# A change to a kernel

A Trainium2 kernel in Tile for eight cores. Each change is traced through the code before it is run; then its result is given, and at the end why.

## The inputs

From the reference program:

~~~python
kernel_name = 'mk_adj_resnorm_d2_adj_r2_d65467'
_drawn_inputs = setup_float32
def setup_float32(seed: int=0):
    np.random.seed(seed)
    _w = jnp.asarray
    def _rec_inputs():
        import jax
        import jax.numpy as jnp
        _gk = jax.random.key(0)
        x = -0.000929 + 1 * jax.random.normal(jax.random.fold_in(_gk, 1), (8192, 64), jnp.float32)
        _a = jax.random.bernoulli(jax.random.fold_in(_gk, 2), 0.000976562, (8192, 8192))
        _a = jnp.logical_or(_a, jnp.swapaxes(_a, -1, -2))
        _a = jnp.logical_or(_a, jnp.eye(8192, dtype=bool))
        _af = _a.astype(jnp.float32)
        _af = _af * jax.random.uniform(jax.random.fold_in(_gk, 3), (8192, 8192), jnp.float32, 0.05, 1)
        adj = _af
        return (x, adj)
    x, adj = _rec_inputs()
    def _L0_gnn_setup():
        import jax, jax.numpy as jnp
        import numpy as np
        N = 8192
        IN_C = 64
        OUT_C = 64
        key = jax.random.key(0)
        k1, k2, k3 = jax.random.split(key, 3)
        x = jax.random.normal(k1, (N, IN_C), dtype=jnp.float32)
        adj = jax.random.uniform(k2, (N, N), dtype=jnp.float32)
        scale = jnp.sqrt(6.0 / (IN_C + OUT_C))
        weight = jax.random.uniform(k3, (IN_C, OUT_C), dtype=jnp.float32, minval=-scale, maxval=scale)
        return {'x': x, 'adj': adj, 'weight': weight}
    _L0_gnn_all = _L0_gnn_setup()
    _L0_gnn_in = {k: v for k, v in _L0_gnn_all.items() if k in ('weight',)}
    del _L0_gnn_all
    def _L1_gnn_setup():
        import jax, jax.numpy as jnp
        import numpy as np
        N = 8192
        IN_C = 64
        OUT_C = 64
        key = jax.random.key(0)
        k1, k2, k3 = jax.random.split(key, 3)
        g_data = jax.random.normal(k1, (N, IN_C), dtype=jnp.float32)
        g_adj = jax.random.uniform(k2, (N, N), dtype=jnp.float32)
        bound = 1.44 * np.sqrt(6.0 / (IN_C + OUT_C))
        W = jax.random.uniform(k3, (IN_C, OUT_C), dtype=jnp.float32, minval=-bound, maxval=bound)
        return {'g_data': g_data, 'g_adj': g_adj, 'W': W}
    _L1_gnn_all = _L1_gnn_setup()
    _L1_gnn_in = {k: v for k, v in _L1_gnn_all.items() if k in ('W',)}
    del _L1_gnn_all
    return {'x': x, 'adj': adj, 'L0_gnn_weight': _L0_gnn_in['weight'], 'L1_gnn_W': _L1_gnn_in['W']}
def setup_float32(seed=0):
    import zlib
    import numpy as np
    out = dict(_drawn_inputs(seed))
    spreads = {}
    factors = {}
    for name, (base, spread) in spreads.items():
        noise = np.random.default_rng([zlib.crc32(name.encode()), seed]).standard_normal(out[name].shape)
        drawn = base * np.exp(spread * noise) if base else spread * noise
        out[name] = jnp.asarray(drawn.astype(out[name].dtype))
    for name, factor in factors.items():
        out[name] = (out[name] * factor).astype(out[name].dtype)
    return out
def setup_inputs():
    return {k: jnp.asarray(v).astype(jnp.bfloat16) for k, v in setup_float32(0).items()}
~~~

## The kernel

This version passes the check below.

~~~python
import concourse.bass as bass
import concourse.tile as tile
from concourse import mybir
from concourse.libnrt import CoreAddress
from concourse.replica_groups import get_dma_mask_from_physical, logical_to_physical_core_id
BF = mybir.dt.bfloat16
F32 = mybir.dt.float32
ALU = mybir.AluOpType
ACT = mybir.ActivationFunctionType
ENG = mybir.EngineType
N, C, P, NCORE, G = 8192, 64, 128, 8, 8
ROWS = N // NCORE
EPS = 1e-5
def input_shard_spec():
    return {"adj": (("core_a", "core_b", "hbm"), None)}
def kernel(tc, ins, outs):
    nc = tc.nc
    x, adj, w0, w1 = ins["x"], ins["adj"], ins["L0_gnn_weight"], ins["L1_gnn_W"]
    out = outs[0]
    groups = [list(range(NCORE))]
    with (
        tc.sbuf_pool(name="big", bufs=1) as big,
        tc.sbuf_pool(name="stage", bufs=6) as stage,
        tc.sbuf_pool(name="small", bufs=2) as small,
        tc.psum_pool(name="pacc", bufs=1) as pacc,
        tc.psum_pool(name="pz", bufs=2) as pz,
        tc.psum_pool(name="pw", bufs=2) as pw,
        tc.collective(
            replica_groups=groups,
            shared_outs=[
                (U := big.tile([P, NCORE, G, C], BF, name="U"))[:],
                (OUT := big.tile([P, NCORE, G, C], BF, name="OUT"))[:],
            ],
            sems=G + 3,
        ) as cc,
    ):
        T = [big.tile([P, 4, 32, P, 2], BF, name=f"T{h}") for h in range(2)]
        V = big.tile([P, NCORE, G, C + 1], BF, name="V")
        xown = big.tile([P, G, C + 1], BF, name="xown")
        uown = big.tile([P, G, C], BF, name="uown")
        oown = big.tile([P, G, C], BF, name="oown")
        ub = big.tile([P, 2, P], BF, name="ub")
        x1p = big.tile([P, G, C], F32, name="x1p")
        x1 = big.tile([P, G, C], F32, name="x1")
        dinv = big.tile([P, G], F32, name="dinv")
        ident = big.tile([P, P], BF, name="ident")
        w0d = big.tile([P, P], BF, name="w0d")
        w1d = big.tile([P, C], BF, name="w1d")
        epst = big.tile([P, 1], F32, name="epst")
        acc = [pacc.tile([P, 8, C], F32, name=f"acc{q}") for q in range(4)]
        xst = T[1][:, 3, 0:16].rearrange("p k r s -> p (k r s)").rearrange("p (R e) -> p R e", R=NCORE)
        for i in range(2):
            nc.sync.dma_start(
                out=xst[:, 4 * i : 4 * i + 4],
                in_=x[i * (N // 2) : (i + 1) * (N // 2), :].rearrange("(R p g) c -> p R (g c)", R=4, g=G),
            )
        nc.vector.memset(w0d[:], 0.0)
        nc.vector.memset(w1d[C:P], 0.0)
        nc.vector.memset(ub[:, :, C:P], 0.0)
        nc.vector.memset(epst[:], EPS)
        nc.gpsimd.dma_start(out=w0d[0:C, 0:C], in_=w0[:, :])
        nc.gpsimd.dma_start(out=w0d[C:P, C:P], in_=w0[:, :])
        nc.gpsimd.dma_start(out=w1d[0:C], in_=w1[:, :])
        pid = nc.gpsimd.partition_id()
        nc.gpsimd.memset(ident[:], 0.0)
        nc.vector.memset(OUT[:], 0.0)
        nc.gpsimd.affine_select(
            out=ident[:], in_=ident[:], compare_op=ALU.not_equal, fill=1.0, base=0,
            pattern=[[-1, P]], channel_multiplier=1,
        )
        nc.gpsimd.memset(V[:, :, :, C : C + 1], 1.0)
        nc.gpsimd.memset(xown[:, :, C : C + 1], 1.0)
        nc.gpsimd.tensor_copy(
            out=xown[:, :, 0:C], in_=xst[:, bass.ds(pid, 1), :].rearrange("p o (g c) -> p (o g) c", g=G)
        )
        av = adj[:, :].rearrange("(t r g) (B a f) -> g t a r B f", t=4, g=G, B=NCORE, a=4)
        def load_rows(g, t):
            st = stage.tile([P, NCORE, 256], BF, name="st")
            for a in range(4):
                nc.sync.dma_start(out=st[32 * a : 32 * a + 32], in_=av[g, t, a])
            nc.vector.transpose(
                T[g // 4][:, g % 4, :, 32 * t : 32 * t + 32, :].rearrange("p k r s -> p k (r s)").bitcast(F32),
                st[:].rearrange("p B f -> p (B f)").bitcast(F32).rearrange("p (B q b) -> p B b q", q=32, b=4),
            )
        ct = {}
        def cols_dma(g, B, side):
            if B // 2 not in ct:
                ct[B // 2] = stage.tile([P, 2, 4, 256], BF, name="st")
            for a in range(4):
                soft = a == 3 or (a == 2 and B % 2 == 1)
                if soft == side:
                    (nc.gpsimd if soft else nc.sync).dma_start(
                        out=ct[B // 2][32 * a : 32 * a + 32, B % 2],
                        in_=av[g, :, a, :, B].rearrange("t r f -> r t f"),
                    )
        def cols_turn(g, B):
            nc.vector.transpose(
                T[g // 4][:, g % 4, 4 * B : 4 * B + 4].rearrange("p k i s -> p k (i s)").bitcast(F32)
                .rearrange("p k (t r) -> p t k r", t=4),
                ct[B // 2][:, B % 2].rearrange("p t f -> p (t f)").bitcast(F32)
                .rearrange("p (t q b) -> p t b q", q=32, b=4),
            )
        xTt = {}
        def vb_in(q):
            pt = pw.tile([P, 4, P], BF, name="pw")
            xv = xst[:, q].rearrange("p (k e) -> p k e", e=P)
            for k in range(4):
                nc.tensor.transpose(pt[:, k, :], xv[:, k, :], ident[:])
            xTt[q] = small.tile([P, 4, P], BF, name="xT")
            nc.scalar.copy(out=xTt[q][:], in_=pt[:])
        def vb_out(q):
            pv = acc[q % 4]
            for k in range(4):
                nc.tensor.matmul(pv[:, 2 * k : 2 * k + 2, :], xTt[q][:, k, :], w0d[:], start=True, stop=True)
            nc.scalar.copy(out=V[:, q, :, 0:C], in_=pv[:])
        zt = {}
        def l0(g, b0=0, b1=NCORE):
            if b0 == 0:
                zt[g] = pz.tile([P, 512], F32, name="z")
                nc.tensor.matmul(zt[g][:, 0 : C + 1], ident[:], xown[:, g, :], start=True, stop=False)
            for R in range(b0, b1):
                for gk in range(G):
                    nc.tensor.matmul(
                        zt[g][:, 0 : C + 1], T[g // 4][:, g % 4, R * 4 + gk // 2, :, gk % 2], V[:, R, gk, :],
                        start=False, stop=(R == NCORE - 1 and gk == G - 1),
                    )
        lnt = {}
        def ln_a(g):
            z = zt[g]
            st6 = small.tile([P, 6], F32, name="st6")
            mv = small.tile([P, 2], F32, name="mv")
            rs = small.tile([P, 2], F32, name="rs")
            m1 = small.tile([P, 1], F32, name="m1")
            sc = small.tile([P, 1], F32, name="sc")
            lnt[g] = (mv, rs, m1, sc)
            nc.vector.bn_stats(out=st6[:], in_=z[:, 0:C])
            nc.vector.tensor_scalar(out=rs[:, 1:2], in0=z[:, C : C + 1], scalar1=1e-30, scalar2=None, op0=ALU.max)
            nc.vector.bn_aggr(out=mv[:], in_=st6[:])
            nc.scalar.activation(out=rs[:, 1:2], in_=rs[:, 1:2], func=ACT.Sqrt)
            nc.scalar.activation(out=rs[:, 0:1], in_=mv[:, 1:2], func=ACT.Sqrt, bias=epst[:])
            nc.vector.tensor_scalar(out=m1[:], in0=z[:, C : C + 1], scalar1=0.0, scalar2=None, op0=ALU.is_gt)
            if g == G - 1:
                nc.vector.tensor_scalar(
                    out=ub[:, g % 2, 0:C], in0=z[:, 0:C], scalar1=mv[:, 0:1], scalar2=None, op0=ALU.subtract
                )
        def ln_b(g):
            mv, rs, m1, sc = lnt[g]
            z = zt[g]
            nb = small.tile([P, 1], F32, name="nb")
            nc.vector.reciprocal(out=rs[:], in_=rs[:])
            if g == G - 1:
                nc.vector.tensor_scalar(
                    out=sc[:], in0=rs[:, 0:1], scalar1=rs[:, 1:2], scalar2=m1[:], op0=ALU.mult, op1=ALU.mult
                )
            nc.vector.tensor_tensor(out=dinv[:, g : g + 1], in0=rs[:, 1:2], in1=m1[:], op=ALU.mult)
            if g < G - 1:
                nc.vector.tensor_scalar(
                    out=nb[:], in0=mv[:, 0:1], scalar1=rs[:, 0:1], scalar2=-1.0, op0=ALU.mult, op1=ALU.mult
                )
                nc.scalar.activation(out=x1[:, g, :], in_=z[:, 0:C], func=ACT.Identity, bias=nb[:], scale=rs[:, 0:1])
                nc.scalar.activation(
                    out=ub[:, g % 2, 0:C], in_=x1[:, g, :], func=ACT.Identity, scale=dinv[:, g : g + 1]
                )
        def resid(g):
            if g == G - 1:
                mv, rs = lnt[g][0:2]
                nc.vector.tensor_scalar(
                    out=x1[:, g, :], in0=zt[g][:, 0:C], scalar1=mv[:, 0:1], scalar2=rs[:, 0:1],
                    op0=ALU.subtract, op1=ALU.mult,
                )
            nc.gpsimd.tensor_scalar(
                out=x1p[:, g, :], in0=uown[:, g, :], scalar1=dinv[:, g : g + 1], scalar2=None, op0=ALU.mult
            )
            nc.gpsimd.tensor_tensor(out=x1p[:, g, :], in0=x1p[:, g, :], in1=x1[:, g, :], op=ALU.add)
        def broadcast(dst, src, sem):
            inc = cc.remote_dma_broadcast_einops(
                dst.rearrange("p R g c -> p R (g c)"), src.rearrange("p g c -> p (g c)"),
                remote_sem=sem, repeat="R p f -> S p R f",
            )
            cc.wait_inc(sem, inc, acquire=[dst])
        uTt = {}
        def exchange_in(g):
            pt = pw.tile([P, P], BF, name="pw")
            uTt[g] = small.tile([P, P], BF, name="uT")
            nc.tensor.transpose(pt[:], ub[:, g % 2, :], ident[:])
            nc.scalar.copy(out=uTt[g][:], in_=pt[:])
        def exchange_out(g):
            pv = pw.tile([P, P], F32, name="pw")
            nc.tensor.matmul(pv[:, 0:C], uTt[g][:], w1d[:], start=True, stop=True)
            if g == G - 1:
                nc.scalar.activation(out=uown[:, g, :], in_=pv[:, 0:C], func=ACT.Identity, scale=lnt[g][3][:])
            else:
                nc.scalar.copy(out=uown[:, g, :], in_=pv[:, 0:C])
            broadcast(U[:, :, g : g + 1, :], uown[:, g : g + 1, :], cc.sems[g])
            resid(g)
        started = set()
        def l1(rows, cols, Rs=range(NCORE)):
            for gr in rows:
                q = gr // 2
                for R in Rs:
                    for g in cols:
                        nc.tensor.matmul(
                            acc[q][:, gr % 2, :],
                            T[gr // 4][:, gr % 4, R * 4 + g // 2, :, g % 2],
                            U[:, R, g, :],
                            start=q not in started, stop=False, skip_group_check=True,
                        )
                        started.add(q)
        yf = big.tile([P, G, C], F32, name="yf")
        st6f = big.tile([P, G, 6], F32, name="st6f")
        mvf = big.tile([P, G, 2], F32, name="mvf")
        rsf = big.tile([P, G, 1], F32, name="rsf")
        nmf = big.tile([P, G, 1], F32, name="nmf")
        def fin_y(gs, dve):
            for g in gs:
                o = acc[g // 2][:, g % 2, :]
                if dve:
                    nc.vector.scalar_tensor_tensor(
                        out=yf[:, g, :], in0=o, scalar=dinv[:, g : g + 1], in1=x1p[:, g, :], op0=ALU.mult, op1=ALU.add
                    )
                else:
                    nc.scalar.activation(out=yf[:, g, :], in_=o, func=ACT.Identity, scale=dinv[:, g : g + 1])
                    nc.gpsimd.tensor_tensor(out=yf[:, g, :], in0=yf[:, g, :], in1=x1p[:, g, :], op=ALU.add)
        def fin_stats(gs):
            for g in gs:
                nc.vector.bn_stats(out=st6f[:, g, :], in_=yf[:, g, :])
        def fin_var(g0, g1):
            for g in range(g0, g1):
                nc.vector.bn_aggr(out=mvf[:, g, :], in_=st6f[:, g, :])
            nc.scalar.activation(out=rsf[:, g0:g1], in_=mvf[:, g0:g1, 1:2], func=ACT.Sqrt, bias=epst[:])
        def fin_norm(g0, g1, who):
            nc.vector.reciprocal(out=rsf[:, g0:g1], in_=rsf[:, g0:g1])
            if "A" in who:
                nc.vector.scalar_tensor_tensor(
                    out=nmf[:, g0:g1], in0=mvf[:, g0:g1, 0:1], scalar=-1.0, in1=rsf[:, g0:g1],
                    op0=ALU.mult, op1=ALU.mult,
                )
            for g, w in zip(range(g0, g1), who):
                if w == "A":
                    nc.scalar.activation(
                        out=oown[:, g, :], in_=yf[:, g, :], func=ACT.Identity, bias=nmf[:, g, :], scale=rsf[:, g, :]
                    )
                else:
                    (nc.vector if w == "V" else nc.gpsimd).tensor_scalar(
                        out=oown[:, g, :], in0=yf[:, g, :], scalar1=mvf[:, g, 0:1], scalar2=rsf[:, g, :],
                        op0=ALU.subtract, op1=ALU.mult,
                    )
        half = [slice(0, 4), slice(4, 8)]
        sends = [slice(0, 4), slice(4, 6), slice(6, 8)]
        def gather_out():
            for arm in tc.SwitchCoreId([ENG.Pool], n=512):
                rank = arm.logical % NCORE
                chip = [
                    logical_to_physical_core_id(arm.logical - rank + r, arm.node_id_4) for r in range(NCORE)
                ]
                if rank:
                    to = CoreAddress.from_physical(chip[0])
                    for i, gs in enumerate(sends):
                        cc.remote_dma(
                            OUT[:, rank, gs, :].rearrange("p g c -> p (g c)"),
                            oown[:, gs, :].rearrange("p g c -> p (g c)"),
                            remote_sem=cc.sems[G + i], pid=to.pnc, routing_id=to.rid,
                            dma_engine_mask=get_dma_mask_from_physical(arm.pa.phys, chip[0]),
                        )
                else:
                    inc = sum(get_dma_mask_from_physical(c, chip[0]).bit_count() for c in chip[1:])
                    for i, gs in enumerate(sends):
                        cc.wait_inc(cc.sems[G + i], inc, acquire=[OUT[:, 1:, gs, :]])
        def store_out():
            ov = out[:, :].rearrange("(R p g) c -> p R g c", R=NCORE, g=G)
            for gs in half:
                nc.sync.dma_start(
                    out=ov[:, 0, gs, :].rearrange("p g c -> p (g c)"), in_=oown[:, gs, :].rearrange("p g c -> p (g c)")
                )
            for gs in half:
                nc.sync.dma_start(
                    out=ov[:, 1:, gs, :].rearrange("p R g c -> p R (g c)"),
                    in_=OUT[:, 1:, gs, :].rearrange("p R g c -> p R (g c)"),
                )
        with tc.manual_schedule(engines={ENG.PE, ENG.DVE, ENG.SP, ENG.Pool, ENG.Activation}):
            for g in range(G - 1):
                for t in range(4):
                    load_rows(g, t)
                    if g == 0:
                        vb_in(2 * t)
                        if t:
                            vb_out(2 * t - 1)
                        vb_in(2 * t + 1)
                        vb_out(2 * t)
                        if t == 3:
                            vb_out(7)
                    if g and t == (2 if g < 3 else 1):
                        ln_a(g - 1)
                    if g >= 3 and t == 2:
                        ln_b(g - 1)
                    if g == 6 and t == 1:
                        cols_dma(7, 0, True)
                        cols_dma(7, 1, True)
                    if g == 6 and t == 3:
                        for B in range(2, NCORE):
                            cols_dma(7, B, True)
                if g and g < 3:
                    ln_b(g - 1)
                l0(g, 0, 4)
                if g:
                    exchange_in(g - 1)
                l0(g, 4, 6)
                if g:
                    exchange_out(g - 1)
                l0(g, 6, 8)
                if 2 <= g < 6:
                    if g == 2:
                        l1([0, 1], [0])
                    l1([g], range(g - 1))
                    l1(range(g + 1), [g - 1])
            for B in range(NCORE):
                cols_dma(7, B, False)
            for B in range(4):
                cols_turn(7, B)
            l0(7, 0, 3)
            ln_a(6)
            l1([6], range(5))
            l0(7, 3, 4)
            cols_turn(7, 4)
            ln_b(6)
            l0(7, 4, 5)
            l1([0, 1], [5])
            exchange_in(6)
            l1([2, 3], [5])
            exchange_out(6)
            for B in range(5, 8):
                cols_turn(7, B)
                l0(7, B, B + 1)
            ln_a(7)
            ln_b(7)
            l1(range(4, 7), [5])
            l1([7], [0])
            exchange_in(7)
            l1([7], [1, 2])
            exchange_out(7)
            l1([7], [3])
            l1(range(4), [6])
            l1([7], [4])
            l1(range(4), [7])
            l1([4, 5], [6])
            l1([4, 5], [7])
            l1([7], [5])
            l1([6, 7], [6])
            l1([6, 7], [7])
            fin_y([0, 1], False)
            fin_y([2, 3], True)
            fin_stats([2, 3, 0, 1])
            fin_y([4, 5], False)
            fin_var(0, 4)
            fin_norm(0, 4, "VPAA")
            fin_stats([4, 5])
            fin_var(4, 6)
            fin_y([6, 7], True)
            fin_stats([6, 7])
            fin_var(6, 8)
            fin_norm(4, 6, "VA")
            fin_norm(6, 8, "VV")
        gather_out()
        store_out()
~~~

## The check

Each version is built for the chip and then run in the instruction-level simulator with its race detector on. The run must end, and the outputs must be finite and agree with the reference within bounds. A version can fail by a data race, a semaphore race, a deadlock, NaN or inf, wrong values, a read of memory that it has not written, or a refusal by the build. The simulator fills memory that was never written with NaN and refuses most reads of bytes that still belong to an earlier tile. Tile gives a tile its slot at its first write; tiles of one tag take their slots in the order in which the code first writes them, while other ready work may be reordered; a deadlock over slots is found when the kernel is built.

## Change 1, to the kernel above

~~~diff
--- before.py
+++ after.py
@@ -227,9 +227,10 @@
         def fin_var(g0, g1):
             for g in range(g0, g1):
                 nc.vector.bn_aggr(out=mvf[:, g, :], in_=st6f[:, g, :])
-            nc.scalar.activation(out=rsf[:, g0:g1], in_=mvf[:, g0:g1, 1:2], func=ACT.Sqrt, bias=epst[:])
+            nc.gpsimd.tensor_scalar(
+                out=rsf[:, g0:g1], in0=mvf[:, g0:g1, 1:2], scalar1=EPS, scalar2=-0.5, op0=ALU.add, op1=ALU.pow
+            )
         def fin_norm(g0, g1, who):
-            nc.vector.reciprocal(out=rsf[:, g0:g1], in_=rsf[:, g0:g1])
             if "A" in who:
                 nc.vector.scalar_tensor_tensor(
                     out=nmf[:, g0:g1], in0=mvf[:, g0:g1, 0:1], scalar=-1.0, in1=rsf[:, g0:g1],
~~~

### Trace

1. The diff has two hunks.
 - `fin_var`: the ScalarE `activation(... func=ACT.Sqrt, bias=epst[:])` into `rsf[:, g0:g1]` becomes a GpSimd `tensor_scalar` with `scalar1=EPS`, `scalar2=-0.5`, `op0=ALU.add`, `op1=ALU.pow`. It touches `mvf` and `rsf`, both SBUF F32.
 - `fin_norm`: the in-place `nc.vector.reciprocal` on `rsf[:, g0:g1]` is removed.
 No tag, bank, semaphore or tile size changes.

2. Does `rsf` still hold what its readers expect? Before, it held sqrt(var + 1e-5), then 1 over that. Now (var + 1e-5) is raised to -0.5, the same value. The readers are `nmf` (mean * -1 * rsf), the ScalarE `scale=rsf[:, g, :]`, and the `subtract`/`mult` form with `scalar2=rsf[:, g, :]`. All three want the reciprocal root, and none wants the plain root.

3. Is every range inverted exactly once? The `fin_var` calls are (0,4), (4,6) and (6,8). The `fin_norm` calls are (0,4), (4,6) and (6,8). The eight columns of `rsf` are each written once, before any read in program order. `ln_b` has its own `reciprocal` on the separate tile `rs`, which is untouched. The values match.

4. Shapes: for (0,4) the input `mvf[:, 0:4, 1:2]` is [128,4,1] with a step of 2 fp32, and the output `rsf[:, 0:4]` is [128,4,1]. For (4,6) and (6,8) both are [128,2,1]. Dim 0 is the partition dim, and the element starts are multiples of 4 bytes. An 8-byte step does not exceed the GpSimd stride cliff, which concerns speed only.

5. Can the power give NaN or inf? `bn_aggr` writes the variance to column 1 of each `mvf` pair, and `bn_stats` has filled `st6f` for those g. For (0,4) `fin_stats([2, 3, 0, 1])` comes earlier; for (4,6) and (6,8) the matching stats also precede. Variance is non-negative up to rounding, and EPS keeps the base positive: a zero variance gives 1e-5^-0.5, about 316. The add comes first as `op0`, so the base is never bare zero. The output is fp32.

6. Is the operand set legal on GpSimd? `mvf` and `rsf` come from `big`, an SBUF pool, so the Trainium skill's PSUM page, which bars GpSimd from PSUM, is not breached. Both scalars are immediates. The kernel already runs GpSimd `tensor_scalar` with one op (`mult`) and with two (`subtract`, `mult` for the "P" arm). Only `pow` is new. The Trainium skill does not say whether GpSimd takes `pow`, so this remains an open risk of a refusal; no printed line settles it.

7. Ordering of the new edges: DVE `bn_aggr` to Pool `tensor_scalar` is a cross-engine read after write on `mvf`. Pool to DVE (`nmf`, "V"), Pool to ScalarE ("A") and Pool to Pool ("P", g=1) are reads of `rsf`. `manual_schedule` fixes the queue order, and Tile still derives waits from tile accesses. For the Pool-to-Pool pair, the Trainium skill's GPSIMD page warns about reads of partitions that a different core wrote. Here g=1 reads `rsf[:, 1, :]` on the same partitions, so each core reads its own 16, and Tile tracks the pair as well. No race follows.

8. Does a fixed order now cycle? The Pool queue runs: adds for g 0,1; adds for g 4,5; power (0,4); "P" for g=1; power (4,6); power (6,8). The adds for 4,5 wait on ScalarE, whose fin_y activations wait on PE. Power (0,4) waits on DVE `bn_aggr` 0..3, which waits on stats of `yf` 0..3, whose Pool adds for 0,1 are already earlier. DVE's `nmf` for (0,4) waits on power (0,4), which depends on earlier work only. DVE `fin_stats([4, 5])` comes after that and needs Pool adds that precede power (0,4). Every edge points back in program order, so no cycle forms.

9. What went with the removed lines? The ScalarE wait on `mvf` and the DVE wait on `rsf` go, and the new Pool accesses carry their own. `epst` still feeds `ln_a`, so its memset is still used. `oown` is written by the same engines as before, and the `gather_out` sends still depend on it. Later Identity activations no longer follow a Sqrt here.

10. Weighing: values, shapes, ordering and queue order all close. The riskiest new access is the Pool write of `rsf[:, g0:g1]` read by DVE and ScalarE, closed by Tile's dependency on that slice. The one remaining doubt is `ALU.pow` on GpSimd at build time. The forecast is a pass.

Verdict before the run: it passes the check (chance of passing: 83 in 100).

### Result

The version was refused by the build.

~~~text
AssertionError: tensor_scalar on nc.gpsimd: op0=add and op1=pow must each be one of bypass, add, subtract, mult, max, min, is_equal, is_gt, is_ge, is_le, is_lt, the Pool engine's TENSOR_SCALAR op set (neuron-cc: NCC_IXCG966 "Instruction engine check failed (Pool)"; a bit-vector op pair is a Vector-engine-only form there, NCC_IBIR766). not_equal and the bit-vector ops run on nc.vector.tensor_scalar; divide, pow, mod and abs_max on neither engine's tensor_scalar
~~~

## Trying a fix

Steps 6 and 10 left exactly this open. The message rejects `op1=ALU.pow` in `fin_var`; `op0=ALU.add` is in Pool's printed set. Neither engine's `tensor_scalar` takes `pow`, so moving it to `nc.vector` fails too; the -0.5 power needs another form, without restoring the reciprocal.

~~~diff
--- before.py
+++ after.py
@@ -229,6 +229,8 @@
                 nc.vector.bn_aggr(out=mvf[:, g, :], in_=st6f[:, g, :])
             nc.gpsimd.tensor_scalar(
-                out=rsf[:, g0:g1], in0=mvf[:, g0:g1, 1:2], scalar1=EPS, scalar2=-0.5, op0=ALU.add, op1=ALU.pow
-            )
+                out=rsf[:, g0:g1], in0=mvf[:, g0:g1, 1:2], scalar1=EPS, scalar2=None, op0=ALU.add
+            )
+            nc.scalar.activation(out=rsf[:, g0:g1], in_=rsf[:, g0:g1], func=ACT.Ln)
+            nc.scalar.activation(out=rsf[:, g0:g1], in_=rsf[:, g0:g1], func=ACT.Exp, scale=-0.5)
         def fin_norm(g0, g1, who):
             if "A" in who:
~~~

Pool keeps the EPS addition, an allowed op; `Ln` then `Exp` with `scale=-0.5` gives the same inverse root on a positive base, so the reciprocal stays removed. Tile orders the in-place accesses to `rsf`, and every wait points back in program order. No tile, semaphore or bank is added. The remaining risks are approximation error, small beside the bf16 output's rounding, and a build objection to the new functions. A pass is expected. Chance of passing: 90 in 100.

The patched version passed the check.

The run confirms that the build takes the patched `fin_var` and that its outputs agree with the reference; it was not run on a chip. The patch cures the fault: `pow` is gone, GpSimd keeps the EPS addition, and the reciprocal stays out of `fin_norm`. It gives up taking ScalarE out of the root, which is now a Pool step and two activations. No other printed line uses `ALU.pow`.

## Why change 1 failed

What decides is the operation set that the build allows each engine's `tensor_scalar`, as the message gives it; operand shapes, values and queue order play no part. Before the change, `fin_var` and `fin_norm` were protected because the root was a ScalarE activation, `ACT.Sqrt`, and its inverse the separate `nc.vector.reciprocal`, so no `tensor_scalar` had to raise a power.

On a chip. The build refuses this version, so no program exists and nothing reaches a chip.

The trace in hindsight. Step 6 reached the right place and left `pow` as "an open risk of a refusal". Its sentence "Only `pow` is new" is false: no GpSimd `tensor_scalar` of the passing kernel uses `add` either. The message's set holds `add`, so that slip does not bear on the fault. Step 10 then outweighed that doubt with value, shape and ordering checks, none of which bears on whether an operation is legal. In effect the forecast assumed that GpSimd's `tensor_scalar` would take `pow` because it takes `mult` and `subtract`.

The printed code showed that `ALU.pow` appears nowhere in the passing kernel. Its GpSimd `tensor_scalar` calls use only `mult` and `subtract`, and each reciprocal root is built from `ACT.Sqrt` and `reciprocal`. That is a hint and not the rule; the message supplies the rule.

Step 1 miscounts the diff: it has one hunk, which holds two edits, one in `fin_var` and one in `fin_norm`. The slip does not bear on the fault. The passing run of the patched version showed no second fault in the lines that it keeps. It does not test the Pool to DVE reads of `rsf` in step 7, since the last write of `rsf` is now a ScalarE activation.

To carry over. When a change gives an instruction an ALU operation that the passing kernel never uses in that instruction on that engine, check it against that engine's permitted set for that very instruction. For `tensor_scalar`, `pow` is refused on both GpSimd and VectorE.
